# Masked cross-attention followed by a slot-routed mixture of experts

A Trainium2 kernel in raw Bass, and a series of changes to it. Each change is traced through the code, then its result is given.

The kernel runs layer norm, multi-head cross-attention and an expert layer with slot dispatch and combine, as five engine programs in one block. The compute engines walk shared event lists such as `prologue`, `attention`, `logits`, `slots`, `experts` and `combine`, and each has a `step` function that issues its own part of an event. Matmul operands are split into a high and a low float32r half, and `PASSES` multiplies high by high, low by high and high by low into one PSUM accumulation. For attention, the eight PSUM banks are divided into three for scores, two for transposes and three rotating accumulators. Counting semaphores such as `split_high`, `split_low`, `late_low`, `acc_full` and `acc_free` order the engines.

## The inputs

The reference program's inputs, by name, type and shape:

~~~text
x: float32 [2, 1024, 256]
ctx_1024: float32 [2, 154, 256]
mask_1x1xSxS2_bk1: bool [1, 1, 1024, 154]
L0_xattn_Wq: float32 [256, 1024]
L0_xattn_bq: float32 [1024]
L0_xattn_Wk: float32 [256, 1024]
L0_xattn_bk: float32 [1024]
L0_xattn_Wv: float32 [256, 1024]
L0_xattn_bv: float32 [1024]
L0_xattn_Wo: float32 [1024, 256]
L0_xattn_bo: float32 [256]
L0_ffn_norm_g: float32 [256]
L0_ffn_norm_b: float32 [256]
L0_ffn_slot_g: float32 [256]
L0_ffn_slot_b: float32 [256]
L0_ffn_scale: float32 [1]
L0_ffn_slot_embeds: float32 [16, 64, 256]
L0_ffn_Wg: float32 [16, 256, 512]
L0_ffn_bg: float32 [16, 512]
L0_ffn_Wu: float32 [16, 256, 512]
L0_ffn_bu: float32 [16, 512]
L0_ffn_Wd: float32 [16, 512, 256]
L0_ffn_bd: float32 [16, 256]
~~~

## The kernel

This version passes the check below. Parts that the changes do not touch are left out, as marked.

~~~python
from contextlib import ExitStack
import numpy as np
import concourse.bass as bass
from concourse import mybir
P = 128
F32 = mybir.dt.float32
F32R = mybir.dt.float32r
BF16 = mybir.dt.bfloat16
U8 = mybir.dt.uint8
ALU = mybir.AluOpType
ACT = mybir.ActivationFunctionType
AX = mybir.AxisListType.X
EPS = 1e-5
MASKED = -1e30
PROLOGUE = [("K", 0), ("split", 1), ("zeros",), ("K", 1), ("K", 2), ("K", 3), ("K", 4), ("LN", 0), ("K", 5), ("XN", 0), ("K", 6), ("K", 7), ("split", 2), ("V", 0, 0, 0), ("V", 0, 0, 1), ("xT", 0, 0), ("xT", 0, 1), ("V", 0, 1, 0), ("V", 0, 1, 1), ("mask",), ("Q", 0, 0), ("Q", 0, 1), ("V", 1, 0, 0), ("V", 1, 0, 1), ("V", 1, 1, 0), ("V", 1, 1, 1), ("split", 3)]
LATER_LOGITS_DVE = {"L": 1, "A": 4}
LATER_SLOTS_ACT = {}
LATER_SLOTS_DVE = {}
LATER_SLOTS_POOL = {}
LATER_EXPERTS_ACT = {}
LATER_EXPERTS_DVE = {}
LATER_COMBINE_ACT = {}
LATER_COMBINE_DVE = {}
WARM = 16
LATER_LOGITS = {"E": 4}
SLOTS_HEAD = [("H", 0), ("H", 1), ("D", 0), ("MX", 1, 0), ("MB", 1, 0), ("MX", 1, 1)]
NS, NT, NA = 3, 2, 3
A_LATE = 5
STORE_LAG = 3
LATER_DVE = {"R": 3.5, "T": 0.5}
LATER_ACT = {"S": 2.5, "Q": 0.5}
STEP = "R1 LN S00 PV0 S01 T0 Q0 R0 PV1 Q1 S10 T1 T2 Y0 XN Y1 S11 xT0 xT1"
PASSES = ((0, 0), (1, 0), (0, 1))
def attention_schedule(groups, quads):
    steps = groups * quads
    order = []
    for n in range(steps + 2):
        g, q = divmod(n, quads)
        now, nxt, last, before = n < steps, n + 1 < steps, 1 <= n <= steps, n >= 2
        norm, result = q == 1 and g + 1 < groups, q == 1 and g >= 1
        parts = {"Q0": [("Q", n + 1, 0)] * nxt, "Q1": [("Q", n + 1, 1)] * nxt,
                 "S00": [("S", n, 0, 0)] * now, "S01": [("S", n, 0, 1)] * now,
                 "S10": [("S", n, 1, 0)] * now, "S11": [("S", n, 1, 1)] * now,
                 "R0": [("R", n, 0)] * now, "R1": [("R", n - 1, 1)] * last,
                 "T0": [("T", n - 1, 0)] * last, "T1": [("T", n - 1, 1)] * last, "T2": [("T", n - 1, 2)] * last,
                 "PV0": [("PV", n - 2, 0)] * before, "PV1": [("PV", n - 2, 1)] * before,
                 "LN": [("LN", g + 1)] * norm, "XN": [("XN", g + 1)] * norm,
                 "Y0": [("Y", g - 1, 0)] * result, "Y1": [("Y", g - 1, 1)] * result,
                 "xT0": [("xT", g + 1, 0)] * (q == quads - 2 and g + 1 < groups and now),
                 "xT1": [("xT", g + 1, 1)] * (q == quads - 2 and g + 1 < groups and now)}
        for part in STEP.split():
            order += parts[part]
    return order
def later(order, by):
    at = [i + by.get(ev[0], 0) for i, ev in enumerate(order)]
    return [order[i] for i in sorted(range(len(order)), key=lambda i: (at[i], i))]
def program(nc, io):
# ... lines 58 to 64 left out
    B, N, D = x.shape
    SK = ctx.shape[1]
    DM = Wq.shape[1]
    DH = 64
    E, SLOTS, _ = slot_embeds.shape
    F = Wg.shape[2]
    KD = D // P
    TILES = B * N // P
    TB = N // P
    GROUPS = TILES // 2
    PAIRS = DM // P
    QUADS = PAIRS // 2
    TAIL = SK - P
    PK = 2 * SK
    T4 = 4 * TAIL
    ES = E * SLOTS
    ST = ES // P
    FT = F // P
    DN = D + 2
    assert D == 2 * P and DM == 1024 and ES == 1024 and F == 512 and B == 2 and T4 <= P
    values = [[("V", b, c, 0), ("V", b, c, 1)] for b in range(B) for c in range(2)]
    prologue = [("cT", k) for k in range(KD)] + [("warm", WARM)] + PROLOGUE
    attention = attention_schedule(GROUPS, QUADS)
    last_q, last_y = attention.index(("Q", GROUPS * QUADS - 1, 1)), attention.index(("Y", GROUPS - 1, 0))
    tail = attention[last_q + 1:last_y]
    for t in range(ST):
        at = (t + 1) * len(tail) // ST
        tail.insert(min(at + t, len(tail)), ("seT", t))
    head = attention[:last_q + 1]
    norms = [("SA",)] + [("SB", t) for t in range(ST)]
    for k, ev in enumerate(norms):
        head.insert(head.index(("S", GROUPS // B * QUADS + 1 + k, 0, 0)), ev)
    attention = head + tail + [("N2", 0), ("N2", 1), ("N2", 2), ("x2T", 0)] + attention[last_y:]
    attention_dve = later(attention, LATER_DVE)
    attention_act = later(attention, LATER_ACT)
    logits = []
    for i in range(TILES):
        logits += [("x2T", i + 1)] * (i + 1 < TILES) + [("N2", i + 3)] * (i + 3 < TILES) + [("L", i)]
        logits += [("A", i)] * (i < TILES - A_LATE)
        logits += {TB: [("MX", 0, 0)], TB + 2: [("MB", 0, 0), ("MX", 0, 1)], TB + 4: [("MB", 0, 1)],
                   TB + 5: [("E", 0)], TB + 6: [("E", 1)], TB + 7: [("E", 2)]}.get(i, [])
    logits_act = later(logits, LATER_LOGITS)
    slots = SLOTS_HEAD
    for n in range(B * ST):
        slots += [("H", n + 2)] * (n + 2 < B * ST) + [("E", n + 3)] * (n + 3 < B * ST) + [("D", n + 1)] * (n + 1 < B * ST)
        slots += [("A", TILES - A_LATE + n)] * (n < A_LATE)
        slots += [("MB", 1, 1)] * (n == 0) + [("sT", n)]
    experts = [("GU", 0)]
    for e in range(E):
        experts += [("GU", e + 1)] * (e + 1 < E) + [("HT", e)] + [("EO", e - 1)] * (e >= 1)
# ... lines 115 to 140 left out
    def sb(stack, name, shape, dt=F32):
        return stack.enter_context(nc.sbuf_tensor(name, shape, dt))
    def halves(stack, name, shape):
        return [sb(stack, name + "_high", shape, F32R), sb(stack, name + "_low", shape, F32R)]
    def sem(name):
        return top.enter_context(nc.semaphore(name))
# ... lines 147 to 163 left out
    def small(name, half, at, shape, dt=F32):
        return nc.alloc_sbuf_tensor_at(name, shape, dt, offset=room + 4 * (half * PAIRS * PK + at))
# ... lines 166 to 233 left out
    RAW = 6
    w_raw = sb(ex, "w_raw", [P, RAW, 1024])
    BW = 2 * F + D
# ... lines 237 to 252 left out
    ps = top.enter_context(nc.psum_tensor("ps", [P, 8, 512], F32))
    def acc(no):
        return ps[:, NS + NT + no % NA, :]
# ... lines 256 to 287 left out
    ATT_END = acc_no[("Y", GROUPS - 1, 1)] + 1
    SLOTS_END = acc_no[("sT", B * ST - 1)] + 1
    EXPERTS_END = acc_no[("EO", E - 1)] + 1
    def wait_used(eng, ev):
        eng.wait_ge(acc_free, acc_no[ev] + 1)
    def wait_done(eng, ev):
        eng.wait_ge(acc_full, acc_no[ev] + 1)
    def weight_piece(e, w):
        return [(w_gu[s][:, e % 2, w] if w < 2 else w_d[s][:, e % 2]) for s in range(2)]
    def weight_half(i, c):
        sizes = [w[:, :, :] if i % 2 == 0 else w[:, :].rearrange("p (k n) -> p k n", k=KD) for w in (wkq, wvo)[i % 2]]
        sizes.append(wraw[:, i % 2].rearrange("p (k n) -> p k n", k=KD))
        return [w[:, :, c * 512:(c + 1) * 512] for w in sizes]
    def key_blocks(p, src):
        keys = src[:, 0:B * SK].rearrange("p (b s) -> p b s", b=B)
        return [(slice(0, DH), slice(0, SK), keys[0:DH]), (slice(DH, P), slice(SK, PK), keys[DH:P])]
    def prologue_over(eng):
        eng.wait_ge(late_low, 6)
        eng.wait_ge(v_low, 2 * B)
        eng.wait_ge(mask_ready, 1)
        wait_done(eng, ("V", B - 1, 1, 1))
    block = top.enter_context(nc.Block())
    @block.sync
    def _(sp):
        sp.dma_start(ctx_main[:], ctx[:, 0:P].rearrange("b p d -> p b d")).then_inc(d_ctx, 16)
        sp.dma_start(ctx_tail[:], ctx[:, P:SK].rearrange("b p d -> p b d")).then_inc(d_ctx, 16)
        weights = [w.rearrange("(k p) n -> p k n", p=P) for w in (Wk, Wv, Wq, Wo)]
        def load_weights(i):
            if i >= 2:
                sp.wait_ge(split_high, 2 * (i - 1))
                sp.wait_ge(*((split_low, 2) if i == 2 else (late_low, 2)))
            k = weights[i].shape[1]
            if i == 0:
                for c in range(2):
                    sp.dma_start(weight_half(0, c)[2], weights[0][:, :, c * 512:(c + 1) * 512]).then_inc(d_w0[c], 16)
                return
            sp.dma_start(wraw[:, i % 2].rearrange("p (k n) -> p k n", k=k), weights[i]).then_inc(d_w[i], 16)
        load_weights(0)
        sp.dma_start(bk_c[:], bk.rearrange("(m p) -> p m", p=P)).then_inc(d_bk, 16)
        x_t = x.rearrange("b (t p) d -> p (b t) d", p=P)
        sp.dma_start(x1[:, 0:2], x_t[:, 0:2]).then_inc(d_x, 16)
        load_weights(1)
        load_weights(2)
        sp.dma_start(bq_c[:], bq.rearrange("(m p) -> p m", p=P)).then_inc(d_small, 16)
        sp.dma_start(bv_c[:], bv.rearrange("(m p) -> p m", p=P)).then_inc(d_small, 16)
        sp.dma_start(bo_b[:], bo.unsqueeze(0).to_broadcast([P, D])).then_inc(d_small, 16)
        sp.dma_start(mask_u8[:], mask.rearrange("a b (t p) k -> p (a b t) k", p=P)).then_inc(d_mask, 16)
        sp.dma_start(x1[:, 2:TILES], x_t[:, 2:TILES]).then_inc(d_x, 16)
        load_weights(3)
# ... lines 337 to 375 left out
    def _(pool):
        steps = [0]
        def link(ins):
            steps[0] += 1
            ins.then_inc(pool_step, 1)
            pool.wait_ge(pool_step, steps[0])
        link(pool.memset(ident[:], 0.0))
        link(pool.affine_select(out=ident[:], in_=ident[:], compare_op=ALU.not_equal, fill=1.0, base=0,
                                pattern=[[-1, P]], channel_multiplier=1))
        pool.tensor_copy(ident16[:], ident[:]).then_inc(const_pool, 1)
        link(pool.memset(quad_mask[:], 1.0))
        link(pool.affine_select(out=quad_mask[:], in_=quad_mask[:], compare_op=ALU.is_ge, fill=0.0, base=0,
                                pattern=[[-TAIL, 4], [0, DH]], channel_multiplier=1))
        pool.affine_select(out=quad_mask[:], in_=quad_mask[:], compare_op=ALU.is_ge, fill=0.0, base=TAIL - 1,
                           pattern=[[TAIL, 4], [0, DH]], channel_multiplier=-1).then_inc(const_pool, 1)
        for s in range(2):
            link(pool.memset(vm[s][:].rearrange("p b q (a d) -> p (b q) a d", a=3)[:, :, 1].bitcast(F32), 0.0))
        link(pool.memset(kbd[0:DH, :, :, :, SK:PK].rearrange("p b s q k -> p (b s q) k").bitcast(F32), 0.0))
        pool.wait_ge(const_dve, 1)
        def step(ev):
            if ev[0] == "zeros":
                pool.wait_ge(late_low, 2)
                link(pool.memset(kbd[DH:P, :, :, :, 0:SK].rearrange("p b s q k -> p (b s q) k").bitcast(F32), 0.0))
                pool.engine_nop().then_inc(zeros_ready, 1)
            elif ev[0] == "split":
                for c in range(2):
                    high, low, raw = weight_half(ev[1], c)
                    pool.wait_ge(split_high, 2 * ev[1] + c + 1)
                    pool.tensor_tensor(low, raw, high, ALU.subtract).then_inc(late_low, 1)
            elif ev[0] == "LN":
                g = ev[1]
                pool.wait_ge(var_ready, g + 1)
                link(pool.tensor_tensor(rstd[:, 0], bmv[:, :, 1], eps[:], ALU.add))
                pool.tensor_tensor(rstd[:, 1], rstd[:, 0], mhalf[:, 0:2], ALU.pow).then_inc(rstd_ready, 1)
            elif ev[0] == "XN":
                g = ev[1]
                if g == 0:
# ... lines 413 to 416 left out
            elif ev[0] == "R":
# ... lines 418 to 422 left out
                pool.tensor_tensor(prob[:, n % 2, :, heads, :], expo[:, n % 2, pp, :, :, 0:P],
                                   prec[:, n % 2, pp].unsqueeze(3).to_broadcast([P, 2, 2, P]), ALU.mult)
                pool.tensor_tensor(prob_t[:, n % 2, :, heads, :], expo[:, n % 2, pp, :, :, P:SK],
                                   prec[:, n % 2, pp].unsqueeze(3).to_broadcast([P, 2, 2, TAIL]), ALU.mult)\
                    .then_inc(norm_ready, 1)
            elif ev[0] == "Y" and ev[2] == 1:
# ... lines 429 to 450 left out
            elif ev[0] == "x2T":
                i = ev[1]
                pool.wait_ge(x2_high, i + 1)
                pool.tensor_tensor(x2[1][:, i, 0:D], x2f[:, i % 3], x2[0][:, i, 0:D], ALU.subtract).then_inc(x2_low, 1)
            elif ev[0] == "E":
                n = ev[1]
                b, t = divmod(n, ST)
                wait_used(pool, ("MB", b, 1))
                if n < 3:
                    wait_done(pool, ("MX", 0, 1))
                    wait_used(pool, ("seT", ST - 1))
                else:
                    pool.wait_ge(d_low, n - 2)
                pool.tensor_tensor(disp_f[n % 3][:], lsb[:, b * TB:(b + 1) * TB, t * P:(t + 1) * P],
                                   nb_b[:, b, t * P:(t + 1) * P].unsqueeze(1).to_broadcast([P, TB, P]), ALU.add)\
                    .then_inc(d_shift, 1)
        for ev in prologue + attention + logits + later(slots, LATER_SLOTS_POOL):
            step(ev)
        wait_used(pool, ("D", B * ST - 1))
        for e, w in pieces:
# ... lines 471 to 473 left out
            pool.wait_ge(w_high, i + 1)
            high, low = weight_piece(e, w)
            pool.tensor_tensor(low, w_raw[:, i % RAW].rearrange("p (k n) -> p k n", k=KD if w == 0 else FT), high,
                               ALU.subtract).then_inc(gate_low if w == 0 else down_low, 1)
    @block.scalar
    def _(act):
        def high_half(ev, dst, src, bias=0.0):
            wait_done(act, ev)
            act.activation(dst, src, ACT.Identity, bias=bias).then_inc(acc_high, 1)
        def split_weights(i):
            if i:
                act.wait_ge(d_w[i], 16)
            if i >= 2:
                wait_done(act, ("K", PAIRS - 1) if i == 2 else ("V", B - 1, 1, 1))
            for c in range(2):
                high, _, raw = weight_half(i, c)
                if i == 0:
                    act.wait_ge(d_w0[c], 16)
                act.activation(high, raw, ACT.Identity, scale=DH ** -0.5 if i == 0 else 1.0).then_inc(split_high, 1)
        def weights_high(e, w):
            i = piece_no[e, w]
            act.wait_ge(d_raw[i % RAW], 16 * (i // RAW + 1))
            if e >= 2:
                act.wait_ge(gu_full, e - 1) if w < 2 else wait_done(act, ("EO", e - 2))
            act.copy(weight_piece(e, w)[0],
                     w_raw[:, i % RAW].rearrange("p (k n) -> p k n", k=KD if w < 2 else FT)).then_inc(w_high, 1)
        split_weights(0)
        act.wait_ge(bk_ready, 1)
        def step(ev):
            no = acc_no.get(ev)
            if ev[0] == "cT":
                high_half(ev, cT[0][:, ev[1]], acc(no)[:, 0:B * SK].rearrange("p (b s) -> p b s", b=B))
            elif ev[0] == "split":
                split_weights(ev[1])
            elif ev[0] == "K":
                p = ev[1]
                wait_done(act, ev)
                for at, cols, src in key_blocks(p, acc(no)):
                    ins = act.activation(kbd[at, :, 0, p, cols], src, ACT.Identity, bias=bk_c[at, p:p + 1])
                ins.then_inc(acc_high, 1)
            elif ev[0] == "V":
# ... lines 515 to 611 left out
            elif ev[0] == "CT":
# ... lines 613 to 615 left out
                if k == 0:
                    for low in (gate_low, up_low, down_low):
                        act.wait_ge(low, E)
                    act.wait_ge(w_high, 3 * E)
                if i >= 2:
                    wait_done(act, ("CO", i - 2))
                act.copy(combT[0][:, i % 2, 4 * c:4 * c + 4].rearrange("p t n -> p (t n)"), ps[:, k % 4, :])\
                    .then_inc(ct_high, 1)
        for ev in prologue + attention_act + logits_act + later(slots, LATER_SLOTS_ACT):
            step(ev)
        wait_done(act, ("D", B * ST - 1))
        act.wait_ge(d_lst, 16 * TILES)
        weights_high(0, 0)
        weights_high(0, 1)
        act.wait_ge(d_bias, 48)
        act.wait_ge(const_dve, 3)
        act.copy(b_row[0:E], b_raw[:]).then_inc(b_high, 1)
        for e, w in pieces[2:6]:
            weights_high(e, w)
        for ev in later(experts, LATER_EXPERTS_ACT) + later(combine, LATER_COMBINE_ACT):
            step(ev)
    @block.vector
    def _(dve):
        steps = [0]
        def link(ins):
            steps[0] += 1
            ins.then_inc(dve_step, 1)
            dve.wait_ge(dve_step, steps[0])
        def low_half(ev, dst, src, high, bias=None):
            dve.wait_ge(acc_high, high_no[ev] + 1)
            if bias is None:
                dve.tensor_tensor(dst, src, high, ALU.subtract).then_inc(acc_free, 1)
            else:
                dve.scalar_tensor_tensor(out=dst, in0=src, scalar=bias, in1=high, op0=ALU.add, op1=ALU.subtract)\
                    .then_inc(acc_free, 1)
        dve.memset(eps[:], EPS)
        dve.memset(mhalf[:], -0.5)
        dve.memset(ones[:], 1.0).then_inc(const_dve, 1)
        def weights_low(e):
            i = piece_no[e, 1]
            high, low = weight_piece(e, 1)
            dve.wait_ge(w_high, i + 1)
            dve.tensor_tensor(low, w_raw[:, i % RAW].rearrange("p (k n) -> p k n", k=KD), high, ALU.subtract)\
                .then_inc(up_low, 1)
        dve.wait_ge(d_bk, 16)
        dve.tensor_scalar(bk_c[:], bk_c[:], DH ** -0.5, None, ALU.mult).then_inc(bk_ready, 1)
        for c in range(2):
            high, low, raw = weight_half(0, c)
            dve.wait_ge(split_high, c + 1)
            dve.scalar_tensor_tensor(out=low, in0=raw, scalar=DH ** -0.5, in1=high, op0=ALU.mult,
                                     op1=ALU.subtract).then_inc(split_low, 1)
        dve.wait_ge(bk_ready, 1)
        dve.wait_ge(const_pool, 2)
        def step(ev):
            no = acc_no.get(ev)
            if ev[0] == "cT":
                k = ev[1]
                low_half(ev, cT[1][:, k], acc(no)[:, 0:B * SK].rearrange("p (b s) -> p b s", b=B), cT[0][:, k])
                if k == KD - 1:
                    wait_used(dve, ev)
                    for s in range(2):
                        for kk in range(KD):
                            ins = dve.tensor_copy(cT4[s][:, kk],
                                                  cT[s][:, kk, :, P:SK].unsqueeze(2).to_broadcast([P, B, 4, TAIL]))
                    ins.then_inc(cT4_ready, 1)
            elif ev[0] == "mask":
                dve.wait_ge(d_mask, 16)
                dve.tensor_scalar(maskb[:], mask_u8[:], MASKED, None, ALU.mult).then_inc(mask_ready, 1)
            elif ev[0] == "K":
                p = ev[1]
                dve.wait_ge(acc_high, high_no[ev] + 1)
                for at, cols, src in key_blocks(p, acc(no)):
                    ins = dve.scalar_tensor_tensor(out=kbd[at, :, 1, p, cols], in0=src, scalar=bk_c[at, p:p + 1],
                                                   in1=kbd[at, :, 0, p, cols], op0=ALU.add, op1=ALU.subtract)
                ins.then_inc(acc_free, 1)
            elif ev[0] == "V":
                _, b, c, t = ev
                m = 4 * b + 2 * c + t
                if t == 0:
                    src = acc(no).rearrange("p (q a d) -> p q a d", q=4, a=2)
                    view = [v[:, b, 4 * c:4 * c + 4, :].rearrange("p q (a d) -> p q a d", a=3)[:, :, 0:3:2] for v in vm]
                    dve.wait_ge(v_high, m + 1)
                    dve.tensor_tensor(view[1], src, view[0], ALU.subtract).then_inc(acc_free, 1)
                else:
                    wait_done(dve, ev)
                    if m >= 2:
                        dve.wait_ge(v_low, m // 2)
                    dve.tensor_tensor(v_f[:], acc(no)[0:T4, :].rearrange("p (q n) -> p q n", q=2),
                                      quad_mask[:].rearrange("p a d -> p (a d)").unsqueeze(1).to_broadcast([T4, 2, 4 * DH]),
                                      ALU.mult).then_inc(v_ready, 1)
                    dve.wait_ge(v_high, m + 1)
                    dve.tensor_tensor(vt[1][:, b, 2 * c:2 * c + 2, :], v_f[:], vt[0][:, b, 2 * c:2 * c + 2, :],
                                      ALU.subtract).then_inc(v_low, 1)
                    dve.wait_ge(v_low, m // 2 + 1)
                    dve.engine_nop().then_inc(acc_free, 1)
            elif ev[0] == "LN":
                g = ev[1]
                dve.wait_ge(d_x, 16 if g == 0 else 32)
                for j in range(2):
                    ins = dve.bn_stats(bst[:, j], x1[:, 2 * g + j])
# ... lines 716 to 719 left out
            elif ev[0] == "XN":
# ... lines 721 to 723 left out
                if g:
                    wait_done(dve, ("xT", g - 1, 1))
                for j in range(2):
                    ins = dve.tensor_scalar(xn[:, j], x1[:, 2 * g + j], bmv[:, j, 0:1], rstd[:, 1, j:j + 1],
# ... lines 728 to 748 left out
            elif ev[0] == "T":
# ... lines 750 to 755 left out
                dve.tensor_tensor(pT[1][0:rows, n % 2, 2 * t:2 * t + tiles],
                                  ps[0:rows, NS + k % NT, 0:tiles * 2 * P].rearrange("p (t n) -> p t n", t=tiles),
                                  pT[0][0:rows, n % 2, 2 * t:2 * t + tiles], ALU.subtract).then_inc(t_free, 1)
            elif ev[0] == "PV":
                _, n, pp = ev
# ... lines 761 to 780 left out
            elif ev[0] == "SB":
# ... lines 782 to 786 left out
                dve.scalar_tensor_tensor(out=se[:, t], in0=se[:, t], scalar=srs[:, 1, t:t + 1], in1=sb_b[:],
                                         op0=ALU.mult, op1=ALU.add).then_inc(se_ready, 1)
            elif ev[0] == "seT":
                t = ev[1]
# ... lines 791 to 793 left out
            elif ev[0] == "N2":
# ... lines 795 to 800 left out
                dve.tensor_scalar(x2f[:, i % 3], x1[:, i], mv2[:, i, 0:1], rstd2[:, i:i + 1],
                                  ALU.subtract, ALU.mult).then_inc(x2_centered, 1)
            elif ev[0] == "x2T":
                i = ev[1]
# ... lines 805 to 821 left out
            elif ev[0] == "MX":
# ... lines 823 to 830 left out
                dve.tensor_tensor(diag[:], ident[:].unsqueeze(1).to_broadcast([P, 4, P]),
                                  part_nb.unsqueeze(2).to_broadcast([P, 4, P]), ALU.mult).then_inc(diag_ready, 1)
            elif ev[0] == "MB":
                _, b, c = ev
                wait_done(dve, ev)
                dve.tensor_copy(nb_b[:, b, c * 512:(c + 1) * 512], acc(no)).then_inc(acc_free, 1)
            elif ev[0] == "H":
                n = ev[1]
                dve.wait_ge(d_high, n + 1)
                if n == 0:
                    dve.wait_ge(l_full, TILES)
                dve.tensor_tensor(disp[1][n % 3], disp_f[n % 3][:], disp[0][n % 3], ALU.subtract).then_inc(d_low, 1)
            elif ev[0] == "D":
                n = ev[1]
# ... lines 845 to 886 left out
            elif ev[0] == "CT":
# ... lines 888 to 891 left out
                dve.tensor_tensor(combT[1][at].rearrange("p t n -> p (t n)"), ps[:, k % 4, :],
                                  combT[0][at].rearrange("p t n -> p (t n)"), ALU.subtract).then_inc(ct_low, 1)
            elif ev[0] == "CO":
                i = ev[1]
# ... lines 896 to 900 left out
                dve.scalar_tensor_tensor(out=outb[:, i % 2], in0=acc(no)[:, 0:D], scalar=crec[:, i:i + 1],
                                         in1=x1[:, i], op0=ALU.mult, op1=ALU.add).then_inc(out_ready, 1)
                dve.wait_ge(out_ready, i + 1)
                dve.engine_nop().then_inc(acc_free, 1)
        for ev in prologue + attention_dve + later(logits, LATER_LOGITS_DVE) + later(slots, LATER_SLOTS_DVE):
            step(ev)
        dve.wait_ge(d_lst, 16 * TILES)
        dve.memset(b_row[:].bitcast(F32), 0.0)
        rows = slice(0, 32 + E)
        dve.tensor_tensor(b_pick[:], ident[rows, 0:E].unsqueeze(2).to_broadcast([32 + E, E, P]),
                          ident[rows, 32:32 + E].unsqueeze(2).to_broadcast([32 + E, E, P]), ALU.add)\
            .then_inc(const_dve, 1)
        weights_low(0)
        dve.wait_ge(const_dve, 3)
        dve.wait_ge(b_high, 1)
        dve.tensor_tensor(b_row[32:32 + E], b_raw[:], b_row[0:E], ALU.subtract).then_inc(b_low, 1)
        weights_low(1)
        for ev in later(experts, LATER_EXPERTS_DVE) + later(combine, LATER_COMBINE_DVE):
            step(ev)
    @block.tensor
    def _(pe):
        def bank(ev):
            no = acc_no[ev]
            if no >= NA:
                pe.wait_ge(acc_free, no - NA + 1)
            return acc(no)
        pe.wait_ge(const_pool, 1)
        pe.wait_ge(d_ctx, 32)
        def step(ev):
            if ev[0] == "warm":
                for _ in range(ev[1]):
                    pe.matmul(ps[:, 0, :], ident16[:], ident16[:].unsqueeze(1).to_broadcast([P, 4, P]),
                              start=True, stop=True)
            elif ev[0] == "cT":
                dst = bank(ev)
                k = ev[1]
                for b in range(B):
                    pe.transpose(dst[:, b * SK:b * SK + P], ctx_main[:, b, k * P:(k + 1) * P], ident[:])
                    ins = pe.transpose(dst[:, b * SK + P:(b + 1) * SK], ctx_tail[:, b, k * P:(k + 1) * P],
                                       ident[0:TAIL, 0:TAIL])
                ins.then_inc(acc_full, 1)
            elif ev[0] == "K":
                p = ev[1]
                dst = bank(ev)
                if p == 0:
                    wait_used(pe, ("cT", KD - 1))
                pe.wait_ge(split_low, 1 + p // 4)
                for n, (s, m) in enumerate(PASSES):
                    for k in range(KD):
                        ins = pe.matmul(dst[:, 0:B * SK], wkq[s][:, k, p * P:(p + 1) * P],
                                        cT[m][:, k].rearrange("p b s -> p (b s)"),
                                        start=(n == 0 and k == 0), stop=(n == 2 and k == KD - 1))
                ins.then_inc(acc_full, 1)
            elif ev[0] == "V":
                _, b, c, t = ev
                dst = bank(ev)
                pe.wait_ge(split_high, 3 + c)
                if (b, c, t) == (0, 0, 0):
                    pe.wait_ge(cT4_ready, 1)
                rows = P if t == 0 else T4
                for n, (s, m) in enumerate(PASSES):
                    if m == 1:
                        pe.wait_ge(late_low, 1 + c)
                    for k in range(KD):
                        lhs = cT[s][:, k, b, 0:P] if t == 0 else cT4[s][:, k, b].rearrange("p a t -> p (a t)")
                        ins = pe.matmul(dst[0:rows, :], lhs, wv[m][:, k, c * F:(c + 1) * F],
                                        start=(n == 0 and k == 0), stop=(n == 2 and k == KD - 1))
                ins.then_inc(acc_full, 1)
            elif ev[0] == "xT":
                _, g, k = ev
                dst = bank(ev)
                pe.wait_ge(xn_ready, g + 1)
                for j in range(2):
                    ins = pe.transpose(dst[:, j * P:(j + 1) * P], xn[:, j, k * P:(k + 1) * P], ident[:])
                ins.then_inc(acc_full, 1)
            elif ev[0] == "Q":
                _, n, pp = ev
                g, q = divmod(n, QUADS)
                p = 2 * q + pp
                dst = bank(ev)
                wait_used(pe, ("xT", g, 1))
                if n <= QUADS:
                    pe.wait_ge(late_low, 3 + p // 4)
                for r, (s, m) in enumerate(PASSES):
                    for k in range(KD):
                        ins = pe.matmul(dst[:, 0:2 * P], wkq[s][:, k, p * P:(p + 1) * P], xT[m][:, k],
                                        start=(r == 0 and k == 0), stop=(r == 2 and k == KD - 1))
                ins.then_inc(acc_full, 1)
            elif ev[0] == "S":
                _, n, pp, j = ev
                g, q = divmod(n, QUADS)
                s_i, tile = s_no[ev], 2 * g + j
                b, p = tile // TB, 2 * q + pp
                if s_i == 0:
                    pe.wait_ge(mask_ready, 1)
                    wait_used(pe, ("K", PAIRS - 1))
                    pe.wait_ge(zeros_ready, 1)
                if s_i >= NS:
                    pe.wait_ge(s_exp, s_i - NS + 1)
                wait_used(pe, ("Q", n, pp))
                dst = ps[:, s_i % NS, 0:PK]
                pe.matmul(dst.rearrange("p (h k) -> p h k", h=2), ident16[:],
                          maskb[:, tile % TB].unsqueeze(1).to_broadcast([P, 2, SK]), start=True, stop=False)
                for r, (s, m) in enumerate(PASSES):
                    ins = pe.matmul(dst, qT[s][:, n % 2, pp, j * P:(j + 1) * P], kbd[:, b, m, p, :],
                                    start=False, stop=(r == 2))
                ins.then_inc(s_full, 1)
            elif ev[0] == "T":
# ... lines 1009 to 1013 left out
                for j in range(2):
                    if t < 2:
                        for h in range(2):
                            ins = pe.transpose(ps[:, NS + k % NT, (2 * h + j) * P:(2 * h + j + 1) * P],
                                               prob[:, n % 2, j, 2 * t + h, 0:P], ident[:])
                    else:
                        ins = pe.transpose(ps[0:T4, NS + k % NT, j * P:(j + 1) * P],
                                           prob_t[:, n % 2, j].rearrange("p h k -> p (h k)"), ident[:])
                ins.then_inc(t_full, 1)
            elif ev[0] == "PV":
# ... lines 1024 to 1030 left out
                for r, (s, m) in enumerate(PASSES):
                    for h in range(2):
                        pe.matmul(dst[:, 0:2 * P], vm[s][:, b, p, h * DH:h * DH + P], pT[m][:, n % 2, 2 * pp + h],
                                  start=(r == 0 and h == 0), stop=False)
                    ins = pe.matmul(dst[:, 0:2 * P], vt[s][:, b, q, pp * P:(pp + 1) * P], pT[m][0:T4, n % 2, 4],
                                    start=False, stop=(r == 2))
                ins.then_inc(acc_full, 1)
            elif ev[0] == "Y":
                _, g, j = ev
                dst = bank(ev)
                for p in range(PAIRS):
                    if p >= PAIRS - 2:
                        wait_used(pe, ("PV", QUADS * g + QUADS - 1, p - PAIRS + 2))
                    if g == 0 and p == 0:
                        pe.wait_ge(late_low, 6)
                    for r, (s, m) in enumerate(PASSES):
                        ins = pe.matmul(dst[:, 0:D], oT[s][:, p, j * P:(j + 1) * P], wo[m][:, p],
                                        start=(p == 0 and r == 0), stop=(p == PAIRS - 1 and r == 2))
                ins.then_inc(acc_full, 1)
            elif ev[0] == "seT":
                t = ev[1]
                dst = bank(ev)
                pe.wait_ge(se_ready, t + 1)
                for k in range(KD):
                    ins = pe.transpose(dst[:, k * P:(k + 1) * P], se[:, t, k * P:(k + 1) * P], ident[:])
                ins.then_inc(acc_full, 1)
            elif ev[0] == "x2T":
# ... lines 1058 to 1178 left out
_INS = ['x', 'ctx_1024', 'mask_1x1xSxS2_bk1', 'L0_xattn_Wq', 'L0_xattn_bq', 'L0_xattn_Wk', 'L0_xattn_bk',
# ... lines 1180 to 1182 left out
def kernel(**inputs):
# ... lines 1184 to 1189 left out
    for name in _INS:
        a = _np.ascontiguousarray(inputs[name])
        arrays[f"in_{name}_dram"] = a
        io[name] = nc.dram_tensor(f"in_{name}_dram", a.shape, _mybir.dt.from_np(a.dtype), kind="ExternalInput").ap()
    shape = inputs["x"].shape
    slots = inputs["L0_ffn_slot_embeds"].shape
    io["out"] = nc.dram_tensor("out_0_dram", shape, _mybir.dt.float32, kind="ExternalOutput").ap()
    io["logits"] = nc.dram_tensor("logits_dram", (shape[0] * shape[1], slots[0] * slots[1]),
# ... lines 1198 to 1202 left out
~~~

## The check

Each version is built for the chip and then run in the instruction-level simulator with its race detector on. The run must end, and the outputs must be finite and agree with the reference within bounds. A version can fail by a data race (a PSUM bank conflict among them), a semaphore race, a deadlock, NaN or inf, wrong values, a read of memory that it has not written, or a refusal by the build. The simulator fills memory that was never written with NaN and refuses most reads of bytes that still belong to an earlier tile.

## Change 1, to the kernel above

This one passes the check and is taken as given; a later change starts from it.

~~~diff
--- before.py
+++ after.py
@@ -651,6 +651,15 @@
         dve.memset(eps[:], EPS)
         dve.memset(mhalf[:], -0.5)
         dve.memset(ones[:], 1.0).then_inc(const_dve, 1)
+        def split_weights(i):
+            for c in range(2):
+                high, low, raw = weight_half(i, c)
+                dve.wait_ge(split_high, 2 * i + c + 1)
+                if i == 0:
+                    dve.scalar_tensor_tensor(out=low, in0=raw, scalar=DH ** -0.5, in1=high, op0=ALU.mult,
+                                             op1=ALU.subtract).then_inc(split_low, 1)
+                else:
+                    dve.tensor_tensor(low, raw, high, ALU.subtract).then_inc(split_low, 1)
         def weights_low(e):
             i = piece_no[e, 1]
             high, low = weight_piece(e, 1)
@@ -659,11 +668,7 @@
                 .then_inc(up_low, 1)
         dve.wait_ge(d_bk, 16)
         dve.tensor_scalar(bk_c[:], bk_c[:], DH ** -0.5, None, ALU.mult).then_inc(bk_ready, 1)
-        for c in range(2):
-            high, low, raw = weight_half(0, c)
-            dve.wait_ge(split_high, c + 1)
-            dve.scalar_tensor_tensor(out=low, in0=raw, scalar=DH ** -0.5, in1=high, op0=ALU.mult,
-                                     op1=ALU.subtract).then_inc(split_low, 1)
+        split_weights(0)
         dve.wait_ge(bk_ready, 1)
         dve.wait_ge(const_pool, 2)
         def step(ev):
~~~

## Change 2, on top of change 1

~~~diff
--- before.py
+++ after.py
@@ -12,15 +12,10 @@
 AX = mybir.AxisListType.X
 EPS = 1e-5
 MASKED = -1e30
-PROLOGUE = [("K", 0), ("split", 1), ("zeros",), ("K", 1), ("K", 2), ("K", 3), ("K", 4), ("LN", 0), ("K", 5), ("XN", 0), ("K", 6), ("K", 7), ("split", 2), ("V", 0, 0, 0), ("V", 0, 0, 1), ("xT", 0, 0), ("xT", 0, 1), ("V", 0, 1, 0), ("V", 0, 1, 1), ("mask",), ("Q", 0, 0), ("Q", 0, 1), ("V", 1, 0, 0), ("V", 1, 0, 1), ("V", 1, 1, 0), ("V", 1, 1, 1), ("split", 3)]
-LATER_LOGITS_DVE = {"L": 1, "A": 4}
+LATER_LOGITS_DVE = {'L': 1, 'A': 4}
 LATER_SLOTS_ACT = {}
 LATER_SLOTS_DVE = {}
 LATER_SLOTS_POOL = {}
-LATER_EXPERTS_ACT = {}
-LATER_EXPERTS_DVE = {}
-LATER_COMBINE_ACT = {}
-LATER_COMBINE_DVE = {}
 WARM = 16
 LATER_LOGITS = {"E": 4}
 SLOTS_HEAD = [("H", 0), ("H", 1), ("D", 0), ("MX", 1, 0), ("MB", 1, 0), ("MX", 1, 1)]
@@ -83,7 +78,9 @@
     DN = D + 2
     assert D == 2 * P and DM == 1024 and ES == 1024 and F == 512 and B == 2 and T4 <= P
     values = [[("V", b, c, 0), ("V", b, c, 1)] for b in range(B) for c in range(2)]
-    prologue = [("cT", k) for k in range(KD)] + [("warm", WARM)] + PROLOGUE
+    prologue = [("cT", k) for k in range(KD)] + [("warm", WARM), ("split", 1), ("K", 0), ("K", 1), ("LN", 0), ("XN", 0)]
+    prologue += [("K", p) for p in range(2, PAIRS)] + [("split", 2)] + values[0] + [("xT", 0, 0), ("xT", 0, 1)]
+    prologue += values[1] + [("mask",), ("Q", 0, 0), ("Q", 0, 1)] + values[2] + values[3] + [("split", 3)]
     attention = attention_schedule(GROUPS, QUADS)
     last_q, last_y = attention.index(("Q", GROUPS * QUADS - 1, 1)), attention.index(("Y", GROUPS - 1, 0))
     tail = attention[last_q + 1:last_y]
@@ -302,10 +299,11 @@
         keys = src[:, 0:B * SK].rearrange("p (b s) -> p b s", b=B)
         return [(slice(0, DH), slice(0, SK), keys[0:DH]), (slice(DH, P), slice(SK, PK), keys[DH:P])]
     def prologue_over(eng):
-        eng.wait_ge(late_low, 6)
+        eng.wait_ge(split_low, 4)
+        eng.wait_ge(late_low, 4)
         eng.wait_ge(v_low, 2 * B)
         eng.wait_ge(mask_ready, 1)
-        wait_done(eng, ("V", B - 1, 1, 1))
+        wait_done(eng, values[-1][1])
     block = top.enter_context(nc.Block())
     @block.sync
     def _(sp):
@@ -315,7 +313,7 @@
         def load_weights(i):
             if i >= 2:
                 sp.wait_ge(split_high, 2 * (i - 1))
-                sp.wait_ge(*((split_low, 2) if i == 2 else (late_low, 2)))
+                sp.wait_ge(split_low, 2 * (i - 1))
             k = weights[i].shape[1]
             if i == 0:
                 for c in range(2):
@@ -391,13 +389,11 @@
         for s in range(2):
             link(pool.memset(vm[s][:].rearrange("p b q (a d) -> p (b q) a d", a=3)[:, :, 1].bitcast(F32), 0.0))
         link(pool.memset(kbd[0:DH, :, :, :, SK:PK].rearrange("p b s q k -> p (b s q) k").bitcast(F32), 0.0))
+        link(pool.memset(kbd[DH:P, :, :, :, 0:SK].rearrange("p b s q k -> p (b s q) k").bitcast(F32), 0.0))
+        pool.engine_nop().then_inc(zeros_ready, 1)
         pool.wait_ge(const_dve, 1)
         def step(ev):
-            if ev[0] == "zeros":
-                pool.wait_ge(late_low, 2)
-                link(pool.memset(kbd[DH:P, :, :, :, 0:SK].rearrange("p b s q k -> p (b s q) k").bitcast(F32), 0.0))
-                pool.engine_nop().then_inc(zeros_ready, 1)
-            elif ev[0] == "split":
+            if ev[0] == "split" and ev[1] >= 2:
                 for c in range(2):
                     high, low, raw = weight_half(ev[1], c)
                     pool.wait_ge(split_high, 2 * ev[1] + c + 1)
@@ -484,7 +480,7 @@
             if i:
                 act.wait_ge(d_w[i], 16)
             if i >= 2:
-                wait_done(act, ("K", PAIRS - 1) if i == 2 else ("V", B - 1, 1, 1))
+                wait_done(act, ("K", PAIRS - 1) if i == 2 else values[-1][1])
             for c in range(2):
                 high, _, raw = weight_half(i, c)
                 if i == 0:
@@ -632,7 +628,7 @@
         act.copy(b_row[0:E], b_raw[:]).then_inc(b_high, 1)
         for e, w in pieces[2:6]:
             weights_high(e, w)
-        for ev in later(experts, LATER_EXPERTS_ACT) + later(combine, LATER_COMBINE_ACT):
+        for ev in experts + combine:
             step(ev)
     @block.vector
     def _(dve):
@@ -683,6 +679,8 @@
                             ins = dve.tensor_copy(cT4[s][:, kk],
                                                   cT[s][:, kk, :, P:SK].unsqueeze(2).to_broadcast([P, B, 4, TAIL]))
                     ins.then_inc(cT4_ready, 1)
+            elif ev[0] == "split" and ev[1] < 2:
+                split_weights(ev[1])
             elif ev[0] == "mask":
                 dve.wait_ge(d_mask, 16)
                 dve.tensor_scalar(maskb[:], mask_u8[:], MASKED, None, ALU.mult).then_inc(mask_ready, 1)
@@ -920,7 +918,7 @@
         dve.wait_ge(b_high, 1)
         dve.tensor_tensor(b_row[32:32 + E], b_raw[:], b_row[0:E], ALU.subtract).then_inc(b_low, 1)
         weights_low(1)
-        for ev in later(experts, LATER_EXPERTS_DVE) + later(combine, LATER_COMBINE_DVE):
+        for ev in experts + combine:
             step(ev)
     @block.tensor
     def _(pe):
@@ -964,8 +962,6 @@
                     pe.wait_ge(cT4_ready, 1)
                 rows = P if t == 0 else T4
                 for n, (s, m) in enumerate(PASSES):
-                    if m == 1:
-                        pe.wait_ge(late_low, 1 + c)
                     for k in range(KD):
                         lhs = cT[s][:, k, b, 0:P] if t == 0 else cT4[s][:, k, b].rearrange("p a t -> p (a t)")
                         ins = pe.matmul(dst[0:rows, :], lhs, wv[m][:, k, c * F:(c + 1) * F],
@@ -985,7 +981,7 @@
                 dst = bank(ev)
                 wait_used(pe, ("xT", g, 1))
                 if n <= QUADS:
-                    pe.wait_ge(late_low, 3 + p // 4)
+                    pe.wait_ge(late_low, 1 + p // 4)
                 for r, (s, m) in enumerate(PASSES):
                     for k in range(KD):
                         ins = pe.matmul(dst[:, 0:2 * P], wkq[s][:, k, p * P:(p + 1) * P], xT[m][:, k],
@@ -1047,7 +1043,7 @@
                     if p >= PAIRS - 2:
                         wait_used(pe, ("PV", QUADS * g + QUADS - 1, p - PAIRS + 2))
                     if g == 0 and p == 0:
-                        pe.wait_ge(late_low, 6)
+                        pe.wait_ge(late_low, 4)
                     for r, (s, m) in enumerate(PASSES):
                         ins = pe.matmul(dst[:, 0:D], oT[s][:, p, j * P:(j + 1) * P], wo[m][:, p],
                                         start=(p == 0 and r == 0), stop=(p == PAIRS - 1 and r == 2))
~~~

The low half of weight 1 moves from Pool to the vector engine's `split_weights`, the `kbd` zeroing moves to Pool's setup, the prologue is reordered, and `late_low` and `split_low` thresholds are renumbered. Two things are to be checked: whether the `V` matmuls read `wv[1]` only after `split_weights(1)` has written it, and whether every `late_low` and `split_low` wait matches its new producers.

The vector engine meets `("split", 1)` behind the two `cT` events and ahead of `("K", 0)`. There `split_weights(1)` waits for `split_high` at 3 and 4 and writes `wv[1]`. The `V` step waits for `split_high`, and `bank` adds `acc_free`: two `cT` and eight `K` accumulators come first, so `("V", 0, 0, 0)` needs 10 - 3 + 1 = 8. The eighth increment is the vector engine's at `("K", 5)`, many operations behind the split. The Trainium skill's page "PSUM — Partial Sum Buffer" states that the vector queue is strict FIFO and that an increment attached to an engine instruction fires on its completion. The write precedes the read. Scalar split 1 needs `d_w[1]` and `LN` 0 needs `d_x` at 16; the sync engine issues both loads without a semaphore wait, so their earlier places make no circle.

`split_low` counts 2 + 2 = 4. `K` asks for 1 and 2, `load_weights(2)` for 2, and `load_weights(3)` and `prologue_over` for 4. `late_low` counts Pool's splits 2 and 3, so 4: `Q` asks for 1 and 2, the halves of weight 2, while `Y` and `prologue_over` ask for 4. The moved memset follows a `link` wait and `zeros_ready` still gets its increment.

Verdict: it passes the check.

Result: the version passed the check.

## Change 3, on top of change 2

~~~diff
--- before.py
+++ after.py
@@ -389,11 +389,12 @@
         for s in range(2):
             link(pool.memset(vm[s][:].rearrange("p b q (a d) -> p (b q) a d", a=3)[:, :, 1].bitcast(F32), 0.0))
         link(pool.memset(kbd[0:DH, :, :, :, SK:PK].rearrange("p b s q k -> p (b s q) k").bitcast(F32), 0.0))
-        link(pool.memset(kbd[DH:P, :, :, :, 0:SK].rearrange("p b s q k -> p (b s q) k").bitcast(F32), 0.0))
-        pool.engine_nop().then_inc(zeros_ready, 1)
         pool.wait_ge(const_dve, 1)
         def step(ev):
-            if ev[0] == "split" and ev[1] >= 2:
+            if ev[0] == "zeros":
+                link(pool.memset(kbd[DH:P, :, :, :, 0:SK].rearrange("p b s q k -> p (b s q) k").bitcast(F32), 0.0))
+                pool.engine_nop().then_inc(zeros_ready, 1)
+            elif ev[0] == "split":
                 for c in range(2):
                     high, low, raw = weight_half(ev[1], c)
                     pool.wait_ge(split_high, 2 * ev[1] + c + 1)
@@ -957,7 +958,7 @@
             elif ev[0] == "V":
                 _, b, c, t = ev
                 dst = bank(ev)
-                pe.wait_ge(split_high, 3 + c)
+                pe.wait_ge(split_low, 3 + c)
                 if (b, c, t) == (0, 0, 0):
                     pe.wait_ge(cT4_ready, 1)
                 rows = P if t == 0 else T4
~~~

Pool's second `kbd` memset and its `zeros_ready` increment return to a `zeros` step, Pool's `split` branch accepts every index, and the `V` matmuls wait on `split_low` instead of `split_high`. Two things are to be checked: whether `prologue` contains an event that makes Pool increment `zeros_ready`, and whether only one engine writes the low half for `split` 1, with `late_low` counts matching their waits.

`prologue` runs two `cT`, `("warm", WARM), ("split", 1), ("K", 0), ("K", 1), ("LN", 0), ("XN", 0)`, the other `K` events, `("split", 2)`, and then the `V`, `xT`, `mask` and `Q` events and `("split", 3)`. It holds no `("zeros",)`, so it never makes Pool increment `zeros_ready`. The first `S` waits for that semaphore at 1, which is a fault, but `S` belongs to `attention`, behind the whole prologue.

Pool's branch is now `elif ev[0] == "split":`. At split 1 Pool waits for `split_high` at 3 and writes the low half from `weight_half(1, 0)`, in `wvo`. The vector engine's `split_weights(1)` waits for the same count and writes the same bytes. Pool's wait on the vector engine, `pool.wait_ge(const_dve, 1)`, covers only the setup memsets, and neither branch waits for the other's increment. The two writes are unordered, a data race long before any `S`.

`late_low` also rises to 6, so split 1's two increments satisfy the `Q` waits for 1 and 2 meant for split 2. That fault too lies behind split 1.

Verdict: it fails with a data race.

Result: the version failed with a data race.

~~~text
RaceCondition: Single-core race (core 0)
WRITE(wvo_low) without proper synchronization with prior op WRITE(wvo_low) which is DVE instruction #13, but this WRITE is only synchronized with DVE instructions through #4.
Prior Instruction I-2743 : DVE TensorTensor wait:S[split_high]>=3 out=[dt.float32r@wvo_low_set:[[2048, 128], [1024, 2], [1, 512]]] in=[dt.float32@wraw_set+2048:[[4096, 128], [1024, 2], [1, 512]], dt.float32r@wvo_high_set:[[2048, 128], [1024, 2], [1, 512]]] op=AluOpType.subtract  update:S[split_low]++1
Current Instruction I-351 :  PL TensorTensor wait:S[split_high]>=3 out=[dt.float32r@wvo_low_set:[[2048, 128], [1024, 2], [1, 512]]] in=[dt.float32@wraw_set+2048:[[4096, 128], [1024, 2], [1, 512]], dt.float32r@wvo_high_set:[[2048, 128], [1024, 2], [1, 512]]] op=AluOpType.subtract  update:S[late_low]++1
~~~

## Change 4, on top of change 2

~~~diff
--- before.py
+++ after.py
@@ -957,7 +957,7 @@
             elif ev[0] == "V":
                 _, b, c, t = ev
                 dst = bank(ev)
-                pe.wait_ge(split_high, 3 + c)
+                pe.wait_ge(split_low, 3 + c)
                 if (b, c, t) == (0, 0, 0):
                     pe.wait_ge(cT4_ready, 1)
                 rows = P if t == 0 else T4
~~~

The tensor engine's `V` step now waits for `split_low` to reach `3 + c`, where it waited for `split_high` to reach the same count. Two things are to be checked: whether `split_low` at `3 + c` implies that both `wv[0]` and `wv[1]` are written for column half `c`, and whether the vector engine can reach those increments without depending on a `V` result.

The vector engine raises `split_low` twice in `split_weights(0)` and twice in `split_weights(1)`, so the count 3 + c comes from the subtraction for half c of weight 1. That instruction writes `wv[1]` for columns `c * 512` to `(c + 1) * 512`, the range that `V` reads with F = 512. It was issued behind `dve.wait_ge(split_high, 2 * i + c + 1)`, which is 3 + c, so the scalar engine had already written `wv[0]` for the same columns. One wait covers both halves.

On the vector queue `("split", 1)` follows only the setup and the two `cT` events. It needs `split_high` at 3 and 4, from the scalar engine's `split_weights(1)`, which waits for `d_w[1]`; the wait on a finished accumulator applies only for `i >= 2`. `load_weights(1)` skips its semaphore waits, since they too need `i >= 2`. The `cT` events need `d_ctx`, `const_pool` and the handovers between the tensor, scalar and vector engines. No step of this chain asks for a `V` result, so `split_low` reaches 4 and no circle forms.

Verdict: it passes the check.

Result: the version passed the check.
